# A change to a kernel

A Trainium2 kernel in raw Bass. Each change is traced through the code before it is run; then its result is given, and at the end why.

## The inputs

From the reference program:

~~~python
kernel_name = 'mk_gnn_resnorm_d1_gnn_r8_b0dc7f'
_drawn_inputs = setup_inputs
def setup_inputs(seed: int=0):
    np.random.seed(seed)
    _w = jnp.asarray
    def _rec_inputs():
        import jax
        import jax.numpy as jnp
        _gk = jax.random.key(seed)
        x = -0.000202 + 1 * jax.random.normal(jax.random.fold_in(_gk, 1), (12500, 64), jnp.float32)
        src = jax.random.randint(jax.random.fold_in(_gk, 2), (200000,), 0, 12500, jnp.int32)
        dst = jax.random.randint(jax.random.fold_in(_gk, 3), (200000,), 0, 12500, jnp.int32)
        _o = jnp.argsort(dst, stable=True)
        src = src[_o]
        dst = dst[_o]
        return (x, src, dst)
    x, src, dst = _rec_inputs()
    def _L0_gnn_setup():
        import jax, jax.numpy as jnp
        import numpy as np
        N_NODES = 12500
        N_EDGES = 150000
        HID = 64
        N_LAYERS = 3
        GAMMA = -0.45
        ZETA = 1.05
        key = jax.random.key(seed)
        ks = jax.random.split(key, 8)
        s = 0.05
        return {'features': jax.random.normal(ks[0], (N_NODES, HID), jnp.float32), 'nb_W': jax.random.normal(ks[1], (N_LAYERS, HID, HID), jnp.float32) * s, 'nb_b': jnp.zeros((N_LAYERS, HID), jnp.float32), 'self_W': jax.random.normal(ks[2], (N_LAYERS, HID, HID), jnp.float32) * s, 'self_b': jnp.zeros((N_LAYERS, HID), jnp.float32), 'att1_W': jax.random.normal(ks[3], (N_LAYERS, 2 * HID, HID), jnp.float32) * s, 'att1_b': jnp.zeros((N_LAYERS, HID), jnp.float32), 'att2_W': jax.random.normal(ks[4], (N_LAYERS, HID, 1), jnp.float32) * s, 'att2_b': jnp.zeros((N_LAYERS, 1), jnp.float32), 'row': jax.random.randint(ks[5], (N_EDGES,), 0, N_NODES, jnp.int32), 'col': jax.random.randint(ks[6], (N_EDGES,), 0, N_NODES, jnp.int32)}
    _L0_gnn_all = _L0_gnn_setup()
    _L0_gnn_in = {k: v for k, v in _L0_gnn_all.items() if k in ('nb_W', 'nb_b', 'self_W', 'self_b', 'att1_W', 'att1_b', 'att2_W', 'att2_b')}
    del _L0_gnn_all
    return {'x': x, 'src': src, 'dst': dst, 'L0_gnn_nb_W': _L0_gnn_in['nb_W'], 'L0_gnn_nb_b': _L0_gnn_in['nb_b'], 'L0_gnn_self_W': _L0_gnn_in['self_W'], 'L0_gnn_self_b': _L0_gnn_in['self_b'], 'L0_gnn_att1_W': _L0_gnn_in['att1_W'], 'L0_gnn_att1_b': _L0_gnn_in['att1_b'], 'L0_gnn_att2_W': _L0_gnn_in['att2_W'], 'L0_gnn_att2_b': _L0_gnn_in['att2_b']}
def setup_inputs(seed=0):
    import zlib
    import numpy as np
    out = dict(_drawn_inputs(seed))
    spreads = {'L0_gnn_nb_b': (0.0, 0.8),
     'L0_gnn_self_b': (0.0, 0.8),
     'L0_gnn_att1_b': (0.0, 0.8),
     'L0_gnn_att2_b': (0.0, 0.8)}
    factors = {'L0_gnn_nb_W': 8.0, 'L0_gnn_self_W': 8.0, 'L0_gnn_att1_W': 8.0, 'L0_gnn_att2_W': 8.0}
    for name, (base, spread) in spreads.items():
        noise = np.random.default_rng([zlib.crc32(name.encode()), seed]).standard_normal(out[name].shape)
        drawn = base * np.exp(spread * noise) if base else spread * noise
        out[name] = jnp.asarray(drawn.astype(out[name].dtype))
    for name, factor in factors.items():
        out[name] = (out[name] * factor).astype(out[name].dtype)
    return out
~~~

## The kernel

This version passes the check below. Parts that the changes do not touch are left out, as marked.

~~~python
import math
from contextlib import ExitStack
import concourse.bass as bass
from concourse import mybir
F32 = mybir.dt.float32
BF16 = mybir.dt.bfloat16
I32 = mybir.dt.int32
ALU = mybir.AluOpType
ACT = mybir.ActivationFunctionType
AX = mybir.AxisListType
ds = bass.ds
GAMMA, ZETA = -0.45, 1.05
PARTS = 128
def ceil_div(a, b):
    return -(-a // b)
class Steps:
    def __init__(self, sem, base=0):
        self.sem, self.base, self.n = sem, base, 0
    def mark(self, instruction):
        self.n += 1
        return instruction.then_inc(self.sem, 1)
    def wait(self, engine):
        engine.wait_ge(self.sem, self.base + self.n)
def build(nc, x, src, dst, nb_W, nb_b, self_W, self_b, att1_W, att1_b, att2_W, att2_b, out):
    NODES, HID = x.shape
    EDGES = src.shape[0]
    LAYERS = nb_W.shape[0]
    U = 8
    GRP = 4
    BLOCKS = ceil_div(NODES, PARTS)
    NODE_STEPS = ceil_div(BLOCKS, 2 * GRP)
    NB = NODE_STEPS * 2 * GRP
    FULL = NODES // PARTS
    LAST = NODES - FULL * PARTS
    EC = EDGES // PARTS
    EREST = EDGES - EC * PARTS
    SORT_STEPS = ceil_div(EC + (EREST > 0), 2 * U)
    ECP = SORT_STEPS * 2 * U
    EMPTY = ECP * PARTS - EDGES
    TILES = ceil_div(EDGES + BLOCKS * PARTS, 8 * U * PARTS) * 8 * U
    A_STEPS = TILES // (2 * U)
    QUADS = TILES // (4 * U)
    K_STEPS = 3 * QUADS
    B_BODIES = QUADS // 2
    AHEAD = 8 * U
    COL_GROUPS = ceil_div(TILES + AHEAD, PARTS)
    SLOTS = max(TILES, ceil_div(EDGES + (BLOCKS + 1) * PARTS + EMPTY, PARTS))
    NONE = BLOCKS + 1
    TABLE = NB * PARTS
    def look_step(b, i):
        return b * 8 + (4 * (i // 3) + i % 3)
    ctx = ExitStack()
    with ctx:
        def sb(name, shape, dt):
            return ctx.enter_context(nc.sbuf_tensor(name, shape, dt))
        def sem(name):
            return ctx.enter_context(nc.semaphore(name))
        def two(name):
            return [sem(f"{name}{h}") for h in range(2)]
        slot_table = nc.dram_tensor("slot_table", (PARTS * SLOTS, 2), I32, kind="Internal").ap()
        qx_table = nc.dram_tensor("qx_table", (TABLE, 2 * HID), F32, kind="Internal").ap()
        y_table = nc.dram_tensor("y_table", (TABLE, HID), F32, kind="Internal").ap()
        kept_x = nc.dram_tensor("kept_x", (3 * QUADS * PARTS, U * HID), F32, kind="Internal").ap()
        col_rows = nc.dram_tensor("col_rows", (COL_GROUPS * PARTS, PARTS), BF16, kind="Internal").ap()
# ... lines 65 to 67 left out
        iota_f = sb("iota_f", [PARTS, PARTS], F32)
# ... lines 69 to 71 left out
        after = sb("after", [PARTS, PARTS], BF16)
        before_f = sb("before_f", [PARTS, PARTS], F32)
        ident_b = sb("ident_b", [PARTS, PARTS], BF16)
        ident_f = sb("ident_f", [PARTS, PARTS], F32)
        zeros_b = sb("zeros_b", [PARTS, 512], BF16)
        ones_f = sb("ones_f", [PARTS, 1], F32)
        real_b = sb("real_b", [PARTS, 1], BF16)
        real_t = sb("real_t", [PARTS, 1], F32)
        eps = sb("eps", [PARTS, 1], F32)
        x_cur = sb("x_cur", [PARTS, NB, HID], F32)
        total = sb("total", [PARTS, NB, HID], F32)
        acc = sb("acc", [PARTS, NB + U, HID], F32)
# ... lines 84 to 88 left out
        stat = sb("stat", [PARTS, 4, NB], F32)
# ... lines 90 to 99 left out
        bucket = p3[:, 8 * ECP:9 * ECP]
        acc_flat = acc[:, :, :].rearrange("p b d -> p (b d)")
        slots_in = acc_flat[:, 0:2 * SLOTS].bitcast(I32).rearrange("p (c w) -> p c w", w=2)
        started = acc_flat[:, 2 * SLOTS:2 * SLOTS + 256].bitcast(BF16)
        counts = acc_flat[:, 2 * SLOTS + 256:2 * SLOTS + 256 + PARTS]
        lane_hits = acc_flat[:, 2 * SLOTS + 384:2 * SLOTS + 384 + ECP // 2].bitcast(BF16)
        col_lo = p3[:, 0:COL_GROUPS * PARTS]
        col_turned = p3[:, COL_GROUPS * PARTS:2 * COL_GROUPS * PARTS].rearrange("p (i e) -> p i e", e=PARTS)
        col_tmp = x_cur[:, :, :].rearrange("p b d -> p (b d)")[:, 0:TILES].bitcast(I32)
# ... lines 109 to 120 left out
        def ring(name, shape, dt):
            return [sb(f"{name}{h}", shape, dt) for h in range(2)]
# ... lines 123 to 136 left out
        def in_p3(shape, dt):
            n = math.prod(shape) * (2 if dt == F32 else 1)
            flat = p3[:, taken[0]:taken[0] + n]
            taken[0] += n
            flat = flat.bitcast(F32) if dt == F32 else flat
            return flat.rearrange("p (k m) -> p k m", m=shape[1])
# ... lines 143 to 151 left out
        cnt = sb("cnt", [PARTS, 4], F32)
        cnt_i = sb("cnt_i", [PARTS, 2], I32)
        cnt_w = sb("cnt_w", [PARTS, PARTS], F32)
        bank = [ctx.enter_context(nc.psum_tensor(f"bank{i}", [PARTS, 512], F32)) for i in range(8)]
# ... lines 156 to 162 left out
        pool_go, pe_go, dve_go, sp_go = sem("pool_go"), sem("pe_go"), sem("dve_go"), sem("sp_go")
        s_iota, s_const, s_open, s_fillsrc, s_fill = (
            sem("s_iota"), sem("s_const"), sem("s_open"), sem("s_fillsrc"), sem("s_fill"))
        s_edges_in = sem("s_edges_in")
        s_chain, s_count = sem("s_chain"), sem("s_count")
        s_hist, s_tiles, s_starts, s_blk, s_blkuse = (
            sem("s_hist"), sem("s_tiles"), sem("s_starts"), sem("s_blk"), sem("s_blkuse"))
        s_pay, s_onehot, s_rank, s_pick, s_rest, s_idx, s_scat = (
            two("s_pay"), two("s_onehot"), two("s_rank"), two("s_pick"), two("s_rest"), two("s_idx"), two("s_scat"))
        s_slot = sem("s_slot")
        s_back, s_edges = sem("s_back"), sem("s_edges")
# ... lines 174 to 182 left out
        m_rows, m_ch, m_sqrt, m_d, m_y, m_yst = (
            sem("m_rows"), sem("m_ch"), sem("m_sqrt"), sem("m_d"), sem("m_y"), sem("m_yst"))
# ... lines 185 to 187 left out
            sem("k_onehot"), sem("k_rows"), sem("k_sel"), sem("k_wt"), sem("k_w"), sem("k_xs"), sem("g_xs"),
            two("k_acc"))
        l_end = sem("l_end")
        f_ch, f_sqrt, f_out, f_done = sem("f_ch"), sem("f_sqrt"), sem("f_out"), sem("f_done")
        ROW_LOADS = 16 * (1 + (EREST > 0))
        loads = [0]
        GOT = 16 * U
        def summed(l, b, i):
            c = i % 3
            return k_o[c], l * (QUADS + (c == 2)) + (b * 2 + (i // 3 + 1 + (c == 2)))
        def joined(l, b, i):
            h = i % 2
            return k_acc[h], l * (K_STEPS // 2 + h) + (b * 3 + (i // 2 + 1 + h))
        block = ctx.enter_context(nc.Block())
        @block.sync
        def _(sp):
            def load(to, of):
                loads[0] += 16
                sp.dma_start(to, of).then_inc(s_load, 16)
# ... lines 207 to 254 left out
                def load_columns(c, at):
                    sp.dma_start(k_cols[c], col_rows[ds(at, U), :].rearrange("t e -> (t e)")
                                 .partition_broadcast(PARTS).rearrange("p (t e) -> p t e", e=PARTS)).then_inc(k_colin[c], 16)
# ... lines 258 to 267 left out
                        sp.sem_inc(sp_go, 1)
                        sp.dma_start(k_x[i % 3][:, :, :], kept_x[ds((b * 6 + i) * PARTS, PARTS), :]
                                     .rearrange("p (k d) -> p k d", k=U)).then_inc(k_xin[i % 3], 16)
            sp.wait_ge(f_out, 1)
            sp.dma_start(out[0:FULL * PARTS, :].rearrange("(b p) d -> p b d", p=PARTS),
                         total[:, 0:FULL, :]).then_inc(f_done, 16)
            if LAST:
                sp.dma_start(out[FULL * PARTS:NODES, :], total[0:LAST, FULL, :]).then_inc(f_done, 16)
            sp.wait_ge(f_done, 16 * (1 + (LAST > 0)))
        @block.gpsimd
        def _(pool):
            pool.iota(iota_i[:, :], [[1, PARTS]], base=0, channel_multiplier=0).then_inc(s_iota, 1)
            pool.iota(part_i[:, :], [[0, 1]], base=0, channel_multiplier=1).then_inc(s_iota, 1)
            pool.wait_ge(s_fill, 16)
            with pool.Fori(0, SORT_STEPS) as g:
                for h in range(2):
                    pool.wait_ge(s_pay[h], g + 1)
                    pool.wait_ge(s_idx[h], g + 1)
                    pool.sem_inc(pool_go, 1)
                    for k in range(U):
                        pool.indirect_dma_start(
                            slot_table, bass.IndirectOffsetOnAxis(ap=index[h][:, k:k + 1], axis=0),
                            pay[h][:, k, :], None).then_inc(s_scat[h], 16)
            with pool.Fori(0, LAYERS) as l:
                pool.wait_ge(n_cur, l + 1)
                pool.sem_inc(pool_go, 1)
                with pool.Fori(0, NODE_STEPS) as b:
                    n = l * NODE_STEPS + b
                    for h in range(2):
                        pool.wait_ge(n_xt[h], n)
                        pool.sem_inc(pool_go, 1)
                        pool.tensor_copy(x_step[h][:, :, :],
                                         x_cur[:, ds((b * 2 + h) * GRP, GRP), :]).then_inc(n_x[h], 1)
                for h in range(2):
                    pool.wait_ge(n_qst[h], (l + 1) * (16 * NODE_STEPS))
                pool.wait_ge(n_xst, (l + 1) * 16)
                pool.sem_inc(pool_go, 1)
                with pool.Fori(0, QUADS) as b:
                    for j in range(4):
                        h = j % 2
                        g = l * A_STEPS + (b * 2 + j // 2)
                        pool.wait_ge(a_idx[h], l * (A_STEPS + 1) + (b * 2 + (j // 2 + 1)))
                        pool.wait_ge(a_add[h], g)
                        if j != 1:
                            pool.wait_ge(a_kept[h], (g if h == 0 else l * QUADS + b + 1) * 16)
                        pool.sem_inc(pool_go, 1)
                        for k in range(U):
                            pool.indirect_dma_start(
                                got[h][:, k, :], None, qx_table,
                                bass.IndirectOffsetOnAxis(ap=index[h][:, k:k + 1], axis=0)
                            ).then_inc(a_got[h], 16)
                for h in range(2):
                    pool.wait_ge(a_kept[h], (l + 1) * (16 * [2 * QUADS, QUADS][h]))
                pool.wait_ge(m_yst, (l + 1) * 16)
                pool.sem_inc(pool_go, 1)
                with pool.Fori(0, B_BODIES) as b:
                    for j in range(2):
                        pool.wait_ge(g_idx[j], l * (B_BODIES + 1) + b + 1)
                        pool.wait_ge(g_o[j], l * B_BODIES + b)
                        pool.sem_inc(pool_go, 1)
                        for k in range(U):
                            pool.indirect_dma_start(
                                got[j][:, k, 0:HID], None, y_table,
                                bass.IndirectOffsetOnAxis(ap=index[j][:, k:k + 1], axis=0)
                            ).then_inc(g_got[j], 16)
        @block.tensor
        def _(pe):
            mm = nc.tensor.matmul
            turn = nc.tensor.transpose
            def plus(to, lhsT, rhs):
                return mm(to, lhsT, rhs, start=False, stop=True, skip_group_check=True)
            pe.wait_ge(s_const, 1)
            pe.wait_ge(s_count, BLOCKS)
            mm(bank[5][:, 0:1], counts, ones_f[:, :], start=True, stop=True).then_inc(s_hist, 1)
            pe.wait_ge(s_tiles, 1)
            mm(bank[7][:, 0:1], before_f[:, :], cnt[:, 1:2], start=True, stop=True).then_inc(s_starts, 1)
            mm(bank_s[:, 0:PARTS], cnt_w[:, :], before_f[:, :], start=True, stop=True, skip_group_check=True)
            with pe.Fori(0, SORT_STEPS) as g:
                for h in range(2):
                    pe.wait_ge(s_onehot[h], g + 1)
                    for k in range(U):
                        plus(bank_s[:, 0:PARTS], upto[:, :], onehot[h][:, k, :]).then_inc(s_rank[h], 1)
                        pe.wait_ge(s_pick[h], g * U + (k + 1))
                        plus(bank_s[:, 0:PARTS], after[:, :], onehot[h][:, k, :]).then_inc(s_rest[h], 1)
# ... lines 352 to 411 left out
                def pick_rows(j, k):
                    pe.wait_ge(k_onehot, l * (K_STEPS + 2) + k + 1)
                    for q in range(2):
                        if not isinstance(k, int):
                            pe.wait_ge(k_sel, l * (2 * (K_STEPS + 1)) + (k - 2) * 2 + (q + 1))
                        for i in range(U // 2):
                            for s in range(3):
                                last = mm(bank_d[j][q][:, i, 0:NB], onehot_t[j][:, q * (U // 2) + i, :],
                                          d3[:, s, :], start=(s == 0), stop=(s == 2))
                        last.then_inc(k_rows, 1)
                def sum_edges(to, hot, rows, at, ready, half):
                    mm(to[:, :], zeros_b[:, 0:PARTS], zeros_b[:, :], start=True, stop=True, skip_group_check=True)
                    for k in range(U):
                        if k % (U // 2) == 0:
                            pe.wait_ge(ready, half + (k // (U // 2) + 1))
                        last = plus(to[:, ds(at[k], HID)], hot[:, k, :], rows[:, k, 0:HID])
                    return last
                def spots(at):
                    pe.load(blk, spot_of[0:1, ds(at, U)])
                    return [pe.snap(r, min_val=0, max_val=(U - 1) * HID) for r in blk]
# ... lines 432 to 453 left out
        def _(act):
            a = nc.scalar
            act.wait_ge(s_edges_in, 1)
            with act.Fori(0, SORT_STEPS) as g:
                for h in range(2):
                    act.wait_ge(s_scat[h], g * GOT)
                    a.copy(pay[h][:, :, :], payload[:, ds((g * 2 + h) * U, U), :]).then_inc(s_pay[h], 1)
            for i in range(COL_GROUPS):
                act.wait_ge(t_turn, i + 1)
                a.copy(col_turned[:, i, :], bank_t[i % 2][:, 0, :]).then_inc(t_copy, 1)
            act.wait_ge(s_edges, 1)
            with act.Fori(0, LAYERS) as l:
                with act.Fori(0, NODE_STEPS) as b:
                    n = l * NODE_STEPS + b
                    for h in range(2):
                        act.wait_ge(n_xt[h], n + 1)
                        a.copy(x_t[h], bank[h][0:HID, :]).then_inc(n_xtc[h], 1)
                    for h in range(2):
                        act.wait_ge(n_f[h], n + 1)
                        act.wait_ge(n_pq[h], n)
                        a.activation(f_t[h], bank[2 + h][:, :], ACT.Relu, bias=bias_cur[:, :]).then_inc(n_fc[h], 1)
                for h in range(2):
                    act.wait_ge(g_idx[h], l * (B_BODIES + 1))
                    a.copy(index[h][:, :], col_id[:, h * U:(h + 1) * U]).then_inc(a_idx[h], 1)
                def spread_turned(h, used):
                    act.wait_ge(a_tr[h], used + 1)
                    act.wait_ge(a_p[h], used)
                    a.copy(onehot_t[h][:, :, :], bank_t[h]).then_inc(a_trc[h], 1)
                spread_turned(0, l * (A_STEPS + 1))
                with act.Fori(0, A_STEPS) as b:
                    g = l * A_STEPS + b
                    for h in range(2):
                        spread_turned(1 - h, [g, l * (A_STEPS + 1) + b + 1][h])
                        act.wait_ge(a_sum[h], g + 1)
                        a.activation(small[h][:, 1, :], small[h][:, 7, :], ACT.Exp, scale=-1.0).then_inc(a_sig[h], 1)
                        act.wait_ge(a_got[h], (g + 1) * GOT)
                        a.copy(index[h][:, :], col_id[:, ds((b * 2 + 2 + h) * U, U)]).then_inc(a_idx[h], 1)
                act.wait_ge(m_ch, l * 8 + 2)
                a.activation(stat[:, 0, :], rows_sum[:, :], ACT.Sqrt).then_inc(m_sqrt, 1)
                for j in range(2):
                    act.wait_ge(a_idx[j], (l + 1) * (A_STEPS + 1))
                    a.copy(index[j][:, :], col_id[:, (4 * j + 3) * U:(4 * j + 4) * U]).then_inc(g_idx[j], 1)
                def scale_rows(rows, by, signal):
                    for k in range(U):
                        last = a.activation(rows[:, k, 0:HID], rows[:, k, 0:HID], ACT.Copy, scale=by(k))
                        if k % (U // 2) == U // 2 - 1:
                            last.then_inc(signal, 1)
                with act.Fori(0, B_BODIES) as b:
                    for i in range(6):
                        act.wait_ge(k_xin[i % 3], (l * QUADS + (b * 2 + (i // 3 + 1))) * 16)
                        act.wait_ge(k_wt, l * (K_STEPS + 1) + b * 6 + (i + 1))
                        scale_rows(k_x[i % 3], lambda k: k_weight[i % 2][:, 1, k:k + 1], k_xs)
                        if i % 3 != 1:
                            continue
                        j = i // 3
                        act.wait_ge(g_got[j], (l * B_BODIES + b + 1) * GOT)
                        scale_rows(got[j], lambda k: mask[:, ds((b * 8 + (4 * j + 3)) * U + k, 1)], g_xs)
                        a.copy(index[j][:, :], col_id[:, ds((b * 8 + (4 * j + 11)) * U, U)]).then_inc(g_idx[j], 1)
            act.wait_ge(f_ch, 5)
            a.activation(stat[:, 2, :], stat[:, 1, :], ACT.Sqrt, bias=eps[:, :], scale=1.0 / HID).then_inc(f_sqrt, 1)
        @block.vector
        def _(dve):
            v = nc.vector
            c = Steps(s_chain)
            shift = PARTS.bit_length() - 1
            def link(instruction, steps=None):
                (steps or c).mark(instruction)
                (steps or c).wait(dve)
            v.memset(row_in[:, EC:ECP], NONE * PARTS)
            v.memset(col_in[:, EC:ECP], 0)
            v.memset(total[:, FULL:NB, :], 0.0)
            v.memset(a1_all[:, :, :], 0.0).then_inc(s_open, 1)
            v.memset(slots_in[:, :, 0], PARTS)
            v.memset(slots_in[:, :, 1], 0).then_inc(s_fillsrc, 1)
            v.memset(zeros_b[:, :], 0.0)
            v.memset(ones_f[:, :], 1.0)
            v.memset(eps[:, :], 1e-5)
            v.memset(counts, 0.0)
            for edges in (row_lo, col_hi, col_id, mask):
                v.memset(edges[:, TILES:TILES + AHEAD], 0)
            dve.wait_ge(s_iota, 2)
            v.tensor_copy(iota_b[:, :], iota_i[:, :])
            v.tensor_copy(iota_f[:, :], iota_i[:, :])
            link(v.tensor_copy(part_f[:, :], part_i[:, :]))
            v.tensor_scalar(upto[:, :], iota_f[:, :], part_f[:, :], None, ALU.is_ge)
            v.tensor_scalar(after[:, :], iota_f[:, :], part_f[:, :], None, ALU.is_lt)
            v.tensor_scalar(before_f[:, :], iota_f[:, :], part_f[:, :], None, ALU.is_gt)
            v.tensor_scalar(ident_b[:, :], iota_f[:, :], part_f[:, :], None, ALU.is_equal)
            v.tensor_scalar(ident_f[:, :], iota_f[:, :], part_f[:, :], None, ALU.is_equal)
            link(v.tensor_scalar(real_t[:, :], part_f[:, :], 0.5, None, ALU.is_gt))
            v.scalar_tensor_tensor(out=real_b[:, :], in0=part_f[:, :], scalar=float(BLOCKS) - 0.5,
                                   in1=real_t[:, :], op0=ALU.is_lt, op1=ALU.mult).then_inc(s_const, 1)
            dve.wait_ge(s_rows, ROW_LOADS)
            v.tensor_scalar(payload[:, :, 0], row_in, PARTS - 1, None, ALU.bitwise_and)
            link(v.tensor_scalar(row_in, row_in, shift, None, ALU.logical_shift_right))
            link(v.tensor_copy(bucket, row_in))
            with dve.Fori(0, BLOCKS) as b:
                v.tensor_scalar(lane_hits, bucket, iota_f[:, ds(b, 1)], 0.0, ALU.is_equal, ALU.add,
                                accum_out=counts[:, ds(b, 1)]).then_inc(s_count, 1)
                dve.wait_ge(s_count, b + 1)
            dve.wait_ge(s_load, loads[0])
            v.tensor_copy(payload[:, :, 1], col_in)
            link(v.tensor_scalar(row_in, row_in, NONE, None, ALU.is_equal))
            v.scalar_tensor_tensor(out=payload[:, :, 0], in0=row_in, scalar=float(PARTS), in1=payload[:, :, 0],
                                   op0=ALU.mult, op1=ALU.add).then_inc(s_edges_in, 1)
            dve.wait_ge(s_hist, 1)
            link(v.tensor_scalar(cnt_i[:, 0:1], bank[5][:, 0:1], float(PARTS - 1), None, ALU.add))
            link(v.tensor_scalar(cnt_i[:, 1:2], cnt_i[:, 0:1], shift, None, ALU.logical_shift_right))
            link(v.tensor_scalar(cnt[:, 1:2], cnt_i[:, 1:2], 1.0, None, ALU.max))
            link(v.tensor_scalar(cnt[:, 2:3], cnt[:, 1:2], float(PARTS), None, ALU.mult))
            v.tensor_copy(cnt_w[:, :], cnt[:, 2:3].to_broadcast([PARTS, PARTS])).then_inc(s_tiles, 1)
            def build_onehot(to, of):
                wide = [PARTS, U, PARTS]
                return v.tensor_tensor(to[:, :, :], iota_b[:, :].unsqueeze(1).to_broadcast(wide),
                                       of.unsqueeze(2).to_broadcast(wide), ALU.is_equal)
# ... lines 569 to 589 left out
            for n, at in enumerate(range(0, TILES, 512)):
                w = min(512, TILES - at)
                for q in range(0, w, PARTS):
                    m = min(PARTS, w - q)
                    last = v.tensor_scalar(started[:, q:q + m], iota_f[:, 0:m], float(at + q), cnt[:, 3:4],
                                           ALU.add, ALU.is_ge)
                last.then_inc(s_blk, 1)
                dve.wait_ge(s_blkuse, n + 1)
                link(v.tensor_copy(block_of[0:1, at:at + w], bank[5][0:1, 0:w]))
# ... lines 599 to 601 left out
            spots = spot_of[0:1, :].rearrange("p (t k) -> p t k", k=U)
            link(v.tensor_tensor(spots, by_step, by_step[:, :, 0:1].to_broadcast(steps_wide), ALU.subtract))
            link(v.tensor_scalar(spot_of[0:1, :], spot_of[0:1, :], float(HID), None, ALU.mult))
            link(v.tensor_scalar(total[:, :, :], total[:, :, :], 2.0, None, ALU.mult))
            dve.wait_ge(s_back, 16)
            slot_col = slots_in[:, 0:TILES, 1]
            v.tensor_copy(row_lo[:, 0:TILES], slots_in[:, 0:TILES, 0])
# ... lines 609 to 612 left out
            link(v.tensor_copy(col_hi[:, 0:TILES], col_tmp))
            link(v.scalar_tensor_tensor(out=col_id[:, 0:TILES], in0=col_id[:, 0:TILES], scalar=float(NB),
                                        in1=col_tmp, op0=ALU.mult, op1=ALU.add))
            v.tensor_scalar(x_cur[:, :, :], total[:, :, :], 0.5, None, ALU.mult).then_inc(s_edges, 1)
            dve.wait_ge(s_edges, 1)
            dve.wait_ge(t_table, 16)
            k_blk, g_blk = dve.alloc_register("k_blk"), dve.alloc_register("g_blk")
            with dve.Fori(0, LAYERS) as l:
                for cur, every in ((w_cur, w_all), (a1_cur, a1_all), (b1_cur, b1_all), (a2_cur, a2_all)):
                    v.tensor_copy(cur[:, :], every[:, ds(l, 1), :].rearrange("p o d -> p (o d)"))
                v.tensor_copy(bias_cur[:, :], bias_all[:, ds(l, 1)])
                v.tensor_copy(b2_cur[:, :], b2_all[:, ds(l, 1)]).then_inc(n_cur, 1)
                dve.wait_ge(n_cur, l + 1)
                dve.sem_inc(dve_go, 1)
                with dve.Fori(0, NODE_STEPS) as b:
                    n = l * NODE_STEPS + b
                    for h in range(2):
# ... lines 630 to 642 left out
                        e.mark(v.tensor_tensor(part[:, :, 2, :], rest[h][:, 1], part[:, :, 1, :], ALU.subtract))
                def spread_onehot(h, at, freed):
                    dve.wait_ge(a_row[h], freed)
                    build_onehot(onehot[h], row_lo[:, ds(at, U)]).then_inc(a_onehot[h], 1)
                spread_onehot(0, 0, l * A_STEPS)
                with dve.Fori(0, A_STEPS) as b:
                    g = l * A_STEPS + b
                    for h in range(2):
                        at = (b * 2 + h) * U
# ... lines 652 to 671 left out
                        link(v.tensor_tensor(sm[:, 4, :], sm[:, 3, :], m3[:, :, 0], ALU.subtract), e)
                        link(v.tensor_copy(m3[:, :, 1], sm[:, 4, :]), e)
                        v.tensor_tensor(m3[:, :, 2], sm[:, 4, :], m3[:, :, 1], ALU.subtract).then_inc(a_m3[h], 1)
                e = Steps(m_ch, l * 8)
                dve.wait_ge(m_rows, l + 1)
                sums = bank_r[:, 0:4 * NB].rearrange("p (b s) -> p b s", s=4)
                link(v.tensor_reduce(rows_sum[:, :], sums[:, :, 0:3], AX.X, ALU.add), e)
# ... lines 679 to 682 left out
                d_wide = d_node[:, :].unsqueeze(2).to_broadcast([PARTS, NB, HID])
                v.tensor_tensor(x_cur[:, :, :], x_cur[:, :, :], d_wide, ALU.mult).then_inc(m_y, 1)
                link(v.tensor_copy(d3[:, 0, :], d_node[:, :]), e)
                link(v.tensor_tensor(stat[:, 2, :], d_node[:, :], d3[:, 0, :], ALU.subtract), e)
                link(v.tensor_copy(d3[:, 1, :], stat[:, 2, :]), e)
                v.tensor_tensor(d3[:, 2, :], stat[:, 2, :], d3[:, 1, :], ALU.subtract).then_inc(m_d, 1)
                e.mark(v.memset(acc[:, :, :], 0.0))
                def look_onehot(c, j, k, turn):
                    dve.wait_ge(k_colin[c], turn * 16)
                    if not isinstance(k, int):
                        dve.wait_ge(k_rows, l * (2 * (K_STEPS + 2)) + (k - 1) * 2)
                    v.tensor_scalar(onehot_t[j][:, :, :], k_cols[c], part_f[:, :], None,
                                    ALU.is_equal).then_inc(k_onehot, 1)
                def look_up(j, k, at):
                    for q in range(2):
                        dve.wait_ge(k_rows, l * (2 * (K_STEPS + 2)) + k * 2 + (q + 1))
                        if q == 0 and not isinstance(k, int):
                            dve.wait_ge(k_sel, l * (2 * (K_STEPS + 1)) + k * 2)
                        for i in range(q * (U // 2), (q + 1) * (U // 2)):
                            last = v.scalar_tensor_tensor(
                                out=picked[:, i, :], in0=iota_b[:, 0:NB], scalar=col_hi[:, ds(at + i, 1)],
                                in1=bank_d[j][q][:, i % (U // 2), 0:NB], op0=ALU.is_equal, op1=ALU.mult,
                                accum_out=k_weight[j][:, 0, i:i + 1])
                        last.then_inc(k_sel, 1)
                    dve.wait_ge(k_sel, l * (2 * (K_STEPS + 1)) + k * 2 + 2)
                    v.tensor_tensor(k_weight[j][:, 1, :], k_weight[j][:, 0, :], mask[:, ds(at, U)],
                                    ALU.mult).then_inc(k_wt, 1)
                def join(blk, sums):
                    first = dve.snap(blk, min_val=0, max_val=BLOCKS - 1)
                    some = acc[:, ds(first, U), :].rearrange("p b d -> p (b d)")
                    return v.tensor_tensor(some, some, sums[:, :], ALU.add)
                def join_last(b, i):
                    if i % 3 == 0:
                        dve.wait_ge(g_acc, l * QUADS + (b * 2 + i // 3))
                    dve.wait_ge(*joined(l, b, i - 2))
                    dve.wait_ge(*summed(l, b, i - 1))
                    join(k_blk, bank[1 + (i - 1) % 2]).then_inc(k_acc[(i - 1) % 2], 1)
                for i in range(2):
                    look_onehot(i, i, i, l * (2 * B_BODIES + 1) + 1)
                look_up(0, 0, 0)
                build_onehot(k_hot[0], row_lo[:, 0:U]).then_inc(k_w, 1)
                e.wait(dve)
                dve.sem_inc(dve_go, 1)
                dve.load(k_blk, block_of[0:1, 0:1])
                with dve.Fori(0, B_BODIES) as b:
                    for i in range(6):
# ... lines 729 to 741 left out
                        if i % 3 == 2:
                            dve.load(g_blk, block_of[0:1, ds(at_g, 1)])
                            dve.wait_ge(*joined(l, b, i - 1))
                            dve.wait_ge(g_o[i // 3], l * B_BODIES + b + 1)
                            join(g_blk, bank[3]).then_inc(g_acc, 1)
                join_last(B_BODIES, 0)
                dve.wait_ge(*joined(l, B_BODIES, -1))
                dve.wait_ge(k_rows, (l + 1) * (2 * (K_STEPS + 2)))
                dve.wait_ge(m_yst, (l + 1) * 16)
                v.tensor_tensor(x_cur[:, :, :], acc[:, 0:NB, :], d_wide, ALU.mult).then_inc(l_end, 1)
                dve.wait_ge(l_end, l * 2 + 1)
                v.tensor_tensor(total[:, :, :], total[:, :, :], x_cur[:, :, :], ALU.add).then_inc(l_end, 1)
                dve.wait_ge(l_end, l * 2 + 2)
            e = Steps(f_ch)
            wide = [PARTS, NB, HID]
            link(v.tensor_reduce(stat[:, 0, :], total[:, :, :], AX.X, ALU.add), e)
            link(v.tensor_scalar(stat[:, 3, :], stat[:, 0, :], 1.0 / HID, None, ALU.mult), e)
            link(v.tensor_tensor(total[:, :, :], total[:, :, :], stat[:, 3, :].unsqueeze(2).to_broadcast(wide),
                                 ALU.subtract), e)
            link(v.tensor_tensor(acc[:, 0:NB, :], total[:, :, :], total[:, :, :], ALU.mult), e)
            link(v.tensor_reduce(stat[:, 1, :], acc[:, 0:NB, :], AX.X, ALU.add), e)
            dve.wait_ge(f_sqrt, 1)
            link(v.reciprocal(stat[:, 0, :], stat[:, 2, :]), e)
            v.tensor_tensor(total[:, :, :], total[:, :, :], stat[:, 0, :].unsqueeze(2).to_broadcast(wide),
                            ALU.mult).then_inc(f_out, 1)
NAMES = {"x": "x", "src": "src", "dst": "dst", "L0_gnn_nb_W": "nb_W", "L0_gnn_nb_b": "nb_b",
         "L0_gnn_self_W": "self_W", "L0_gnn_self_b": "self_b", "L0_gnn_att1_W": "att1_W",
         "L0_gnn_att1_b": "att1_b", "L0_gnn_att2_W": "att2_W", "L0_gnn_att2_b": "att2_b"}
def kernel(**inputs):
# ... lines 771 to 775 left out
    for name, arg in NAMES.items():
        a = np.ascontiguousarray(inputs[name])
        arrays[f"in_{arg}"] = a
        args[arg] = nc.dram_tensor(f"in_{arg}", a.shape, mybir.dt.from_np(a.dtype), kind="ExternalInput").ap()
    shape = inputs["x"].shape
    args["out"] = nc.dram_tensor("out_0", shape, F32, kind="ExternalOutput").ap()
# ... lines 782 to 785 left out
~~~

## The check

Each version is built for the chip and then run in the instruction-level simulator with its race detector on. The run must end, and the outputs must be finite and agree with the reference within bounds. A version can fail by a data race, a semaphore race, a deadlock, NaN or inf, wrong values, a read of memory that it has not written, or a refusal by the build. The simulator fills memory that was never written with NaN and refuses most reads of bytes that still belong to an earlier tile. The race detector takes semaphore waits and drains, with what follows from them, as order. Queue order serves between TensorE's matmuls and transposes, except in the row-tile case below; on another engine it does not order a compute instruction's write after an earlier compute instruction's read, whatever the distance. It also counts as data races, when nothing orders them, two engines on one PSUM bank and 32-partition quadrant, reads included; two matmuls from different row tiles of one tiling mode into one bank and quadrant; and two Pool instructions in which different Q7 cores both read or both write the same 16 partitions, the cores being counted from each operand's start partition. A wait on an engine's compute instruction covers its earlier compute instructions. Most reads of SBUF or PSUM bytes last written under another tensor's name are refused, padding included.

## Change 1, to the kernel above

~~~diff
--- before.py
+++ after.py
@@ -30,6 +30,7 @@
     BLOCKS = ceil_div(NODES, PARTS)
     NODE_STEPS = ceil_div(BLOCKS, 2 * GRP)
     NB = NODE_STEPS * 2 * GRP
+    PIECES = 8 if NB % 8 == 0 else 2
     FULL = NODES // PARTS
     LAST = NODES - FULL * PARTS
     EC = EDGES // PARTS
@@ -46,6 +47,7 @@
     COL_GROUPS = ceil_div(TILES + AHEAD, PARTS)
     SLOTS = max(TILES, ceil_div(EDGES + (BLOCKS + 1) * PARTS + EMPTY, PARTS))
     NONE = BLOCKS + 1
+    HIST_STEPS = ceil_div(BLOCKS, 2)
     TABLE = NB * PARTS
     def look_step(b, i):
         return b * 8 + (4 * (i // 3) + i % 3)
@@ -74,7 +76,6 @@
         ident_b = sb("ident_b", [PARTS, PARTS], BF16)
         ident_f = sb("ident_f", [PARTS, PARTS], F32)
         zeros_b = sb("zeros_b", [PARTS, 512], BF16)
-        ones_f = sb("ones_f", [PARTS, 1], F32)
         real_b = sb("real_b", [PARTS, 1], BF16)
         real_t = sb("real_t", [PARTS, 1], F32)
         eps = sb("eps", [PARTS, 1], F32)
@@ -101,8 +102,10 @@
         acc_flat = acc[:, :, :].rearrange("p b d -> p (b d)")
         slots_in = acc_flat[:, 0:2 * SLOTS].bitcast(I32).rearrange("p (c w) -> p c w", w=2)
         started = acc_flat[:, 2 * SLOTS:2 * SLOTS + 256].bitcast(BF16)
-        counts = acc_flat[:, 2 * SLOTS + 256:2 * SLOTS + 256 + PARTS]
-        lane_hits = acc_flat[:, 2 * SLOTS + 384:2 * SLOTS + 384 + ECP // 2].bitcast(BF16)
+        down = acc_flat[:, 2 * SLOTS + 256:2 * SLOTS + 256 + PARTS]
+        band = acc_flat[:, 2 * SLOTS + 384:2 * SLOTS + 384 + PARTS].bitcast(BF16)
+        hits = [acc_flat[:, 2 * SLOTS + 512 + h * ECP // 2:2 * SLOTS + 512 + (h + 1) * ECP // 2].bitcast(BF16)
+                for h in range(2)]
         col_lo = p3[:, 0:COL_GROUPS * PARTS]
         col_turned = p3[:, COL_GROUPS * PARTS:2 * COL_GROUPS * PARTS].rearrange("p (i e) -> p i e", e=PARTS)
         col_tmp = x_cur[:, :, :].rearrange("p b d -> p (b d)")[:, 0:TILES].bitcast(I32)
@@ -164,7 +167,7 @@
         s_iota, s_const, s_open, s_fillsrc, s_fill = (
             sem("s_iota"), sem("s_const"), sem("s_open"), sem("s_fillsrc"), sem("s_fill"))
         s_edges_in = sem("s_edges_in")
-        s_chain, s_count = sem("s_chain"), sem("s_count")
+        s_chain, s_hits, s_hitsum = sem("s_chain"), two("s_hits"), two("s_hitsum")
         s_hist, s_tiles, s_starts, s_blk, s_blkuse = (
             sem("s_hist"), sem("s_tiles"), sem("s_starts"), sem("s_blk"), sem("s_blkuse"))
         s_pay, s_onehot, s_rank, s_pick, s_rest, s_idx, s_scat = (
@@ -188,10 +191,13 @@
             sem("k_onehot"), sem("k_rows"), sem("k_sel"), sem("k_wt"), sem("k_w"), sem("k_xs"), sem("g_xs"),
             two("k_acc"))
         l_end = sem("l_end")
-        f_ch, f_sqrt, f_out, f_done = sem("f_ch"), sem("f_sqrt"), sem("f_out"), sem("f_done")
+        f_ch, f_mid, f_sq, f_var, f_sqrt, f_out, f_done = (
+            sem("f_ch"), sem("f_mid"), sem("f_sq"), sem("f_var"), sem("f_sqrt"), sem("f_out"), sem("f_done"))
         ROW_LOADS = 16 * (1 + (EREST > 0))
         loads = [0]
         GOT = 16 * U
+        def piece(c):
+            return slice(c * (NB // PIECES), (c + 1) * (NB // PIECES))
         def summed(l, b, i):
             c = i % 3
             return k_o[c], l * (QUADS + (c == 2)) + (b * 2 + (i // 3 + 1 + (c == 2)))
@@ -268,12 +274,18 @@
                         sp.sem_inc(sp_go, 1)
                         sp.dma_start(k_x[i % 3][:, :, :], kept_x[ds((b * 6 + i) * PARTS, PARTS), :]
                                      .rearrange("p (k d) -> p k d", k=U)).then_inc(k_xin[i % 3], 16)
-            sp.wait_ge(f_out, 1)
-            sp.dma_start(out[0:FULL * PARTS, :].rearrange("(b p) d -> p b d", p=PARTS),
-                         total[:, 0:FULL, :]).then_inc(f_done, 16)
-            if LAST:
-                sp.dma_start(out[FULL * PARTS:NODES, :], total[0:LAST, FULL, :]).then_inc(f_done, 16)
-            sp.wait_ge(f_done, 16 * (1 + (LAST > 0)))
+            done = 0
+            for c in range(PIECES):
+                first, end = piece(c).start, min(piece(c).stop, FULL)
+                sp.wait_ge(f_out, c + 1)
+                if first < end:
+                    sp.dma_start(out[first * PARTS:end * PARTS, :].rearrange("(b p) d -> p b d", p=PARTS),
+                                 total[:, first:end, :]).then_inc(f_done, 16)
+                    done += 16
+                if LAST and piece(c).start <= FULL < piece(c).stop:
+                    sp.dma_start(out[FULL * PARTS:NODES, :], total[0:LAST, FULL, :]).then_inc(f_done, 16)
+                    done += 16
+            sp.wait_ge(f_done, done)
         @block.gpsimd
         def _(pool):
             pool.iota(iota_i[:, :], [[1, PARTS]], base=0, channel_multiplier=0).then_inc(s_iota, 1)
@@ -337,8 +349,16 @@
             def plus(to, lhsT, rhs):
                 return mm(to, lhsT, rhs, start=False, stop=True, skip_group_check=True)
             pe.wait_ge(s_const, 1)
-            pe.wait_ge(s_count, BLOCKS)
-            mm(bank[5][:, 0:1], counts, ones_f[:, :], start=True, stop=True).then_inc(s_hist, 1)
+            mm(bank[5][:, :], zeros_b[:, 0:PARTS], zeros_b[:, :], start=True, stop=True, skip_group_check=True)
+            with pe.Fori(0, HIST_STEPS) as b:
+                for h in range(2):
+                    pe.wait_ge(s_hits[h], b + 1)
+                    for at in range(0, ECP, 512):
+                        w = min(512, ECP - at)
+                        last = plus(bank[5][:, 0:w], band[:, ds(b * 2 + (PARTS - 2 * HIST_STEPS + h), PARTS)],
+                                    hits[h][:, at:at + w])
+                    last.then_inc(s_hitsum[h], 1)
+            plus(bank[5][:, 0:8], zeros_b[:, 0:PARTS], zeros_b[:, 0:8]).then_inc(s_hist, 1)
             pe.wait_ge(s_tiles, 1)
             mm(bank[7][:, 0:1], before_f[:, :], cnt[:, 1:2], start=True, stop=True).then_inc(s_starts, 1)
             mm(bank_s[:, 0:PARTS], cnt_w[:, :], before_f[:, :], start=True, stop=True, skip_group_check=True)
@@ -488,7 +508,7 @@
                         a.activation(small[h][:, 1, :], small[h][:, 7, :], ACT.Exp, scale=-1.0).then_inc(a_sig[h], 1)
                         act.wait_ge(a_got[h], (g + 1) * GOT)
                         a.copy(index[h][:, :], col_id[:, ds((b * 2 + 2 + h) * U, U)]).then_inc(a_idx[h], 1)
-                act.wait_ge(m_ch, l * 8 + 2)
+                act.wait_ge(m_ch, l * 7 + 2)
                 a.activation(stat[:, 0, :], rows_sum[:, :], ACT.Sqrt).then_inc(m_sqrt, 1)
                 for j in range(2):
                     act.wait_ge(a_idx[j], (l + 1) * (A_STEPS + 1))
@@ -509,8 +529,13 @@
                         act.wait_ge(g_got[j], (l * B_BODIES + b + 1) * GOT)
                         scale_rows(got[j], lambda k: mask[:, ds((b * 8 + (4 * j + 3)) * U + k, 1)], g_xs)
                         a.copy(index[j][:, :], col_id[:, ds((b * 8 + (4 * j + 11)) * U, U)]).then_inc(g_idx[j], 1)
-            act.wait_ge(f_ch, 5)
-            a.activation(stat[:, 2, :], stat[:, 1, :], ACT.Sqrt, bias=eps[:, :], scale=1.0 / HID).then_inc(f_sqrt, 1)
+            for c in range(PIECES):
+                some = piece(c)
+                act.wait_ge(f_mid, c + 1)
+                a.activation(acc[:, some, :], total[:, some, :], ACT.Square).then_inc(f_sq, 1)
+                act.wait_ge(f_var, c + 1)
+                a.activation(stat[:, 2, some], stat[:, 1, some], ACT.Sqrt, bias=eps[:, :],
+                             scale=1.0 / HID).then_inc(f_sqrt, 1)
         @block.vector
         def _(dve):
             v = nc.vector
@@ -526,15 +551,17 @@
             v.memset(slots_in[:, :, 0], PARTS)
             v.memset(slots_in[:, :, 1], 0).then_inc(s_fillsrc, 1)
             v.memset(zeros_b[:, :], 0.0)
-            v.memset(ones_f[:, :], 1.0)
             v.memset(eps[:, :], 1e-5)
-            v.memset(counts, 0.0)
+            v.memset(band[:, 0:PARTS - 1], 0.0)
+            v.memset(band[:, PARTS - 1:PARTS], 1.0)
+            v.memset(band[:, PARTS:2 * PARTS], 0.0)
             for edges in (row_lo, col_hi, col_id, mask):
                 v.memset(edges[:, TILES:TILES + AHEAD], 0)
             dve.wait_ge(s_iota, 2)
             v.tensor_copy(iota_b[:, :], iota_i[:, :])
             v.tensor_copy(iota_f[:, :], iota_i[:, :])
             link(v.tensor_copy(part_f[:, :], part_i[:, :]))
+            v.tensor_scalar(down, iota_f[:, :], -1.0, float(PARTS - 1), ALU.mult, ALU.add)
             v.tensor_scalar(upto[:, :], iota_f[:, :], part_f[:, :], None, ALU.is_ge)
             v.tensor_scalar(after[:, :], iota_f[:, :], part_f[:, :], None, ALU.is_lt)
             v.tensor_scalar(before_f[:, :], iota_f[:, :], part_f[:, :], None, ALU.is_gt)
@@ -547,17 +574,19 @@
             v.tensor_scalar(payload[:, :, 0], row_in, PARTS - 1, None, ALU.bitwise_and)
             link(v.tensor_scalar(row_in, row_in, shift, None, ALU.logical_shift_right))
             link(v.tensor_copy(bucket, row_in))
-            with dve.Fori(0, BLOCKS) as b:
-                v.tensor_scalar(lane_hits, bucket, iota_f[:, ds(b, 1)], 0.0, ALU.is_equal, ALU.add,
-                                accum_out=counts[:, ds(b, 1)]).then_inc(s_count, 1)
-                dve.wait_ge(s_count, b + 1)
+            with dve.Fori(0, HIST_STEPS) as b:
+                for h in range(2):
+                    dve.wait_ge(s_hitsum[h], b)
+                    v.tensor_scalar(hits[h], bucket, down[:, ds(b * 2 + (PARTS - 2 * HIST_STEPS + h), 1)], None,
+                                    ALU.is_equal).then_inc(s_hits[h], 1)
             dve.wait_ge(s_load, loads[0])
             v.tensor_copy(payload[:, :, 1], col_in)
             link(v.tensor_scalar(row_in, row_in, NONE, None, ALU.is_equal))
             v.scalar_tensor_tensor(out=payload[:, :, 0], in0=row_in, scalar=float(PARTS), in1=payload[:, :, 0],
                                    op0=ALU.mult, op1=ALU.add).then_inc(s_edges_in, 1)
             dve.wait_ge(s_hist, 1)
-            link(v.tensor_scalar(cnt_i[:, 0:1], bank[5][:, 0:1], float(PARTS - 1), None, ALU.add))
+            link(v.tensor_reduce(cnt[:, 0:1], bank[5][:, :], AX.X, ALU.add))
+            link(v.tensor_scalar(cnt_i[:, 0:1], cnt[:, 0:1], float(PARTS - 1), None, ALU.add))
             link(v.tensor_scalar(cnt_i[:, 1:2], cnt_i[:, 0:1], shift, None, ALU.logical_shift_right))
             link(v.tensor_scalar(cnt[:, 1:2], cnt_i[:, 1:2], 1.0, None, ALU.max))
             link(v.tensor_scalar(cnt[:, 2:3], cnt[:, 1:2], float(PARTS), None, ALU.mult))
@@ -602,7 +631,6 @@
             spots = spot_of[0:1, :].rearrange("p (t k) -> p t k", k=U)
             link(v.tensor_tensor(spots, by_step, by_step[:, :, 0:1].to_broadcast(steps_wide), ALU.subtract))
             link(v.tensor_scalar(spot_of[0:1, :], spot_of[0:1, :], float(HID), None, ALU.mult))
-            link(v.tensor_scalar(total[:, :, :], total[:, :, :], 2.0, None, ALU.mult))
             dve.wait_ge(s_back, 16)
             slot_col = slots_in[:, 0:TILES, 1]
             v.tensor_copy(row_lo[:, 0:TILES], slots_in[:, 0:TILES, 0])
@@ -613,7 +641,7 @@
             link(v.tensor_copy(col_hi[:, 0:TILES], col_tmp))
             link(v.scalar_tensor_tensor(out=col_id[:, 0:TILES], in0=col_id[:, 0:TILES], scalar=float(NB),
                                         in1=col_tmp, op0=ALU.mult, op1=ALU.add))
-            v.tensor_scalar(x_cur[:, :, :], total[:, :, :], 0.5, None, ALU.mult).then_inc(s_edges, 1)
+            v.tensor_copy(x_cur[:, :, :], total[:, :, :]).then_inc(s_edges, 1)
             dve.wait_ge(s_edges, 1)
             dve.wait_ge(t_table, 16)
             k_blk, g_blk = dve.alloc_register("k_blk"), dve.alloc_register("g_blk")
@@ -623,7 +651,7 @@
                 v.tensor_copy(bias_cur[:, :], bias_all[:, ds(l, 1)])
                 v.tensor_copy(b2_cur[:, :], b2_all[:, ds(l, 1)]).then_inc(n_cur, 1)
                 dve.wait_ge(n_cur, l + 1)
-                dve.sem_inc(dve_go, 1)
+                v.tensor_tensor(total[:, :, :], total[:, :, :], x_cur[:, :, :], ALU.add).then_inc(l_end, 1)
                 with dve.Fori(0, NODE_STEPS) as b:
                     n = l * NODE_STEPS + b
                     for h in range(2):
@@ -645,6 +673,7 @@
                     dve.wait_ge(a_row[h], freed)
                     build_onehot(onehot[h], row_lo[:, ds(at, U)]).then_inc(a_onehot[h], 1)
                 spread_onehot(0, 0, l * A_STEPS)
+                v.memset(acc[:, :, :], 0.0).then_inc(l_end, 1)
                 with dve.Fori(0, A_STEPS) as b:
                     g = l * A_STEPS + b
                     for h in range(2):
@@ -672,7 +701,7 @@
                         link(v.tensor_tensor(sm[:, 4, :], sm[:, 3, :], m3[:, :, 0], ALU.subtract), e)
                         link(v.tensor_copy(m3[:, :, 1], sm[:, 4, :]), e)
                         v.tensor_tensor(m3[:, :, 2], sm[:, 4, :], m3[:, :, 1], ALU.subtract).then_inc(a_m3[h], 1)
-                e = Steps(m_ch, l * 8)
+                e = Steps(m_ch, l * 7)
                 dve.wait_ge(m_rows, l + 1)
                 sums = bank_r[:, 0:4 * NB].rearrange("p (b s) -> p b s", s=4)
                 link(v.tensor_reduce(rows_sum[:, :], sums[:, :, 0:3], AX.X, ALU.add), e)
@@ -686,7 +715,6 @@
                 link(v.tensor_tensor(stat[:, 2, :], d_node[:, :], d3[:, 0, :], ALU.subtract), e)
                 link(v.tensor_copy(d3[:, 1, :], stat[:, 2, :]), e)
                 v.tensor_tensor(d3[:, 2, :], stat[:, 2, :], d3[:, 1, :], ALU.subtract).then_inc(m_d, 1)
-                e.mark(v.memset(acc[:, :, :], 0.0))
                 def look_onehot(c, j, k, turn):
                     dve.wait_ge(k_colin[c], turn * 16)
                     if not isinstance(k, int):
@@ -721,7 +749,7 @@
                     look_onehot(i, i, i, l * (2 * B_BODIES + 1) + 1)
                 look_up(0, 0, 0)
                 build_onehot(k_hot[0], row_lo[:, 0:U]).then_inc(k_w, 1)
-                e.wait(dve)
+                dve.wait_ge(l_end, l * 3 + 2)
                 dve.sem_inc(dve_go, 1)
                 dve.load(k_blk, block_of[0:1, 0:1])
                 with dve.Fori(0, B_BODIES) as b:
@@ -749,21 +777,25 @@
                 dve.wait_ge(k_rows, (l + 1) * (2 * (K_STEPS + 2)))
                 dve.wait_ge(m_yst, (l + 1) * 16)
                 v.tensor_tensor(x_cur[:, :, :], acc[:, 0:NB, :], d_wide, ALU.mult).then_inc(l_end, 1)
-                dve.wait_ge(l_end, l * 2 + 1)
-                v.tensor_tensor(total[:, :, :], total[:, :, :], x_cur[:, :, :], ALU.add).then_inc(l_end, 1)
-                dve.wait_ge(l_end, l * 2 + 2)
+                dve.wait_ge(l_end, l * 3 + 3)
             e = Steps(f_ch)
-            wide = [PARTS, NB, HID]
-            link(v.tensor_reduce(stat[:, 0, :], total[:, :, :], AX.X, ALU.add), e)
-            link(v.tensor_scalar(stat[:, 3, :], stat[:, 0, :], 1.0 / HID, None, ALU.mult), e)
-            link(v.tensor_tensor(total[:, :, :], total[:, :, :], stat[:, 3, :].unsqueeze(2).to_broadcast(wide),
-                                 ALU.subtract), e)
-            link(v.tensor_tensor(acc[:, 0:NB, :], total[:, :, :], total[:, :, :], ALU.mult), e)
-            link(v.tensor_reduce(stat[:, 1, :], acc[:, 0:NB, :], AX.X, ALU.add), e)
-            dve.wait_ge(f_sqrt, 1)
-            link(v.reciprocal(stat[:, 0, :], stat[:, 2, :]), e)
-            v.tensor_tensor(total[:, :, :], total[:, :, :], stat[:, 0, :].unsqueeze(2).to_broadcast(wide),
-                            ALU.mult).then_inc(f_out, 1)
+            wide = [PARTS, NB // PIECES, HID]
+            for c in range(PIECES + 1):
+                if c < PIECES:
+                    some = piece(c)
+                    mean = stat[:, 3, some].unsqueeze(2).to_broadcast(wide)
+                    link(v.tensor_tensor(total[:, some, :], total[:, some, :], x_cur[:, some, :], ALU.add), e)
+                    link(v.tensor_reduce(stat[:, 0, some], total[:, some, :], AX.X, ALU.add), e)
+                    link(v.tensor_scalar(stat[:, 3, some], stat[:, 0, some], 1.0 / HID, None, ALU.mult), e)
+                    v.tensor_tensor(total[:, some, :], total[:, some, :], mean, ALU.subtract).then_inc(f_mid, 1)
+                if c > 0:
+                    some = piece(c - 1)
+                    scale = stat[:, 0, some].unsqueeze(2).to_broadcast(wide)
+                    dve.wait_ge(f_sq, c)
+                    v.tensor_reduce(stat[:, 1, some], acc[:, some, :], AX.X, ALU.add).then_inc(f_var, 1)
+                    dve.wait_ge(f_sqrt, c)
+                    link(v.reciprocal(stat[:, 0, some], stat[:, 2, some]), e)
+                    v.tensor_tensor(total[:, some, :], total[:, some, :], scale, ALU.mult).then_inc(f_out, 1)
 NAMES = {"x": "x", "src": "src", "dst": "dst", "L0_gnn_nb_W": "nb_W", "L0_gnn_nb_b": "nb_b",
          "L0_gnn_self_W": "self_W", "L0_gnn_self_b": "self_b", "L0_gnn_att1_W": "att1_W",
          "L0_gnn_att1_b": "att1_b", "L0_gnn_att2_W": "att2_W", "L0_gnn_att2_b": "att2_b"}
~~~

### Trace

1. The diff, in order.
 - New constants `PIECES` and `HIST_STEPS`. `ones_f` goes.
 - `counts` and `lane_hits` (views of `acc`) become `down`, `band` and `hits[0..1]`.
 - `s_count` becomes `s_hits`, `s_hitsum`. `f_mid`, `f_sq`, `f_var` and the helper `piece` are new.
 - SP stores the output in pieces behind `f_out`.
 - PE accumulates the histogram into `bank[5]`.
 - ACT: the `m_ch` base becomes `l * 7`, and the tail runs Square and Sqrt by pieces.
 - DVE: memsets of `band`, `down`, the hit loop, and a `tensor_reduce` of `bank[5]` into `cnt[:, 0:1]`.
 - DVE: doubling and halving of `total` removed; the residual add moves to the layer start; the `acc` memset moves before the A loop; `l_end` has base `l * 3`.
 - DVE: the final normalisation is pipelined by pieces.

2. Shapes. NODES 12500 gives BLOCKS 98, NODE_STEPS 13, NB 104, PIECES 8 of 13 blocks, FULL 97, LAST 84. EC is 1562, EREST 64, SORT_STEPS 98, ECP 1568. EMPTY is 704. TILES is 1664 and SLOTS is ceil(213376/128) = 1667. `acc` holds 112*64 = 7168 fp32 columns. `slots_in` takes 0:3334, `started` 3334:3590, `down` 3590:3718, `band` 3718:3846, `hits[0]` 3846:4630, `hits[1]` 4630:5414. Nothing overlaps and 5414 is below 7168. In bf16, `band` is 256 wide and each `hits` is 1568 wide.

3. Is every byte of these views written before its read? `band` is set at 0:127, 127:128 and 128:256. `down` is written after `link(v.tensor_copy(part_f...))`, whose wait covers `iota_f`. `s_const` is raised by a later DVE instruction, so PE's wait covers `band` and `zeros_b`. `hits[h]` is written full width from `bucket`, after `s_rows` and a link. All are views of the tensor `acc`, so the name agrees.

4. Does the index give the right count? The offset is `b*2 + 30 + h`. Trip 0 gives 30 and 31, trip 24 gives 78 and 79, trip 48 gives 126 and 127. At offset o the single 1 of `band` (column 127) is output row 127-o, and `down[o]` is 127-o. Offset 30 compares with bucket 97 and adds to row 97; offset 127 serves bucket 0. Rows 0..97 are each served once. Padding has bucket 99, never compared, as in the old loop to 97. The highest slice is 127+128 = 255, within 256. Bucket values and 0/1 hits are exact in bf16.

5. PSUM bits in `bank[5]`. The zero matmul with `start=True` writes all 512 columns and 128 partitions, so it clears and then sets the bits everywhere. The chunks at 0, 512, 1024 and 1536 have widths 512, 512, 512, 32 and fold onto columns from 0. With `start=False` each adds where the bit is set, as the Trainium skill's PSUM page states. DVE's reduce over 512 columns gives the total, exact in fp32. Adding 127 gives the old `cnt_i[:, 0:1]`. A single matmul output stays in one bank, and lhsT/rhs are both bf16 in SBUF.

6. Handshake. DVE waits `s_hitsum[h] >= b`, writes, and raises `s_hits[h]` to b+1; PE waits b+1, reads, and raises `s_hitsum[h]`. Trip 0 passes at 0; trip 48 needs 48 and leaves 49. Each semaphore has one incrementing engine. PE then issues a zero `plus` raising `s_hist`; the Trainium skill's TensorE page says matmuls complete in program order, so DVE's `s_hist` wait covers all matmuls before its read. PE next writes `bank[7]` after `s_tiles`, which follows DVE's linked read.

7. The removed `s_count` waits also closed the DVE loop. Could the following instructions collide with the last hit instructions? They write `payload` and `row_in`; the hits read `bucket` and `down`. `row_in` was already read by the linked copy into `bucket`. Any later reuse of that area stands behind links and `s_hist`. No pair remains.

8. Values of `total`. Before: doubled once, then each layer's result added at the layer's end. Now: layer 0 adds x_cur = x giving 2x, layer 1 adds x1, layer 2 adds x2, and the tail adds x3. The sum and its order are the same. The copy to `x_cur` follows the link on the last reader of `col_tmp`, and `s_load` was already waited for.

9. Layer-start add against other users. Pool reads `x_cur` too, read against read. The next `x_cur` write is the multiplication by `d_wide`, behind `m_ch` links raised by later DVE instructions; those waits cover the add's read. The previous `x_cur` write is covered by `dve.wait_ge(s_edges, 1)` in layer 0 and by `dve.wait_ge(l_end, l * 3 + 3)` in layers 1 and 2. The removed `dve_go` increment stood between the `n_cur` wait and the loop; a real instruction now stands there.

10. `l_end` counts. Layer l raises it three times: add, memset, `x_cur`. Layer 0 waits 2 and 3, layer 1 waits 5 and 6, layer 2 waits 8 and 9. DVE alone raises it in the printed lines. `m_ch` had 8 marks including the memset; three after `d_node` plus the first leave three in the omitted lines 679 to 682, so 7 without the memset. ACT's +2 falls before both.

11. The earlier `acc` memset. In layer 0 it could hit live setup data: `slots_in` reads precede the awaited `s_edges`; `started` reads by PE end with `s_blkuse`; `hits` and `band` reads end with `s_hist`. In layers 1 and 2 the last reader of `acc` is the `x_cur` product, awaited through `l_end`. The first join follows `dve.wait_ge(l_end, l * 3 + 2)`. No printed A-phase line uses `acc`; the omitted view declarations are not guessed at.

12. What else did `e.wait(dve)` cover? The `d3` write has its own `m_d`, and DVE's later `k_sel` waits cover every earlier DVE instruction. Nothing is exposed.

13. Tail, pieces 0, 3 and 7. c=0: linked add, sum, mean, then subtract raises `f_mid` to 1. ACT waits 1, squares into `acc[:, 0:13]`, raises `f_sq` to 1. At c=1 DVE raises `f_mid` to 2, waits `f_sq` 1, reduces and raises `f_var` to 1, waits `f_sqrt` 1, takes the linked reciprocal, multiplies. At c=4 the same serves piece 3 with 4. At c=8 no new piece exists; `f_sq` 8 implies the subtract of piece 7, since ACT waited for `f_mid` 8. DVE is one piece ahead, so no wait cycle forms.

14. Tail memory. The reciprocal overwrites `stat[:, 0, some]`, read by the linked mean step. ACT reads `total` for Square; the rescale follows `f_sq`. `eps` is long written. `acc` was last read before `l_end` 9, known to ACT through `f_mid`. Square on fp32 SBUF is an ordinary activation.

15. Stores. Piece c covers blocks 13c to 13c+13; piece 7 covers 91:97 plus the 84-row remainder at block 97. That is nine DMAs, `done` = 144, waited for once in full. Later DVE writes go to other pieces.

16. Resources. SBUF only loses `ones_f`. Semaphores grow by six; the full count is partly left out.

17. Weighing. No fault follows from the printed lines. The riskiest access is the early `acc` memset over setup views, closed by `s_hist`, `s_blkuse` and `s_edges`; next is the accumulation in `bank[5]`, closed by the zeroing matmul. The forecast is that it runs to the end with matching values; hidden views of `acc` are the residual risk.

Verdict before the run: it passes the check (chance of passing: 88 in 100).

### Result

The version passed the check.

## Why change 1 passed

A near version deadlocked:

~~~text
DeadlockException: Deadlock detected!
simulate(): machine quiescent with 8 timeline(s) still parked — deadlock:
  Core 0: DVE waits for an instruction of its own.
  The program has branches, so an instruction said to be still to come may never run.
  Core 0: DVE is stuck at I-3742 (TensorScalarPtr, kernel.py:708): m_ch (Sem187) is 8 and must be >= 9. DVE I-3736 (TensorReduce, kernel.py:707) adds 1 on each pass of its loop, and DVE is stuck in that loop at I-3742; 6 more instructions would add to it.
[cut]
~~~

From that version to this one:

~~~diff
--- before.py
+++ after.py
@@ -509,5 +509,5 @@
                         act.wait_ge(a_got[h], (g + 1) * GOT)
                         a.copy(index[h][:, :], col_id[:, ds((b * 2 + 2 + h) * U, U)]).then_inc(a_idx[h], 1)
-                act.wait_ge(m_ch, l * 8 + 2)
+                act.wait_ge(m_ch, l * 7 + 2)
                 a.activation(stat[:, 0, :], rows_sum[:, :], ACT.Sqrt).then_inc(m_sqrt, 1)
                 for j in range(2):
@@ -702,5 +702,5 @@
                         link(v.tensor_copy(m3[:, :, 1], sm[:, 4, :]), e)
                         v.tensor_tensor(m3[:, :, 2], sm[:, 4, :], m3[:, :, 1], ALU.subtract).then_inc(a_m3[h], 1)
-                e = Steps(m_ch, l * 8)
+                e = Steps(m_ch, l * 7)
                 dve.wait_ge(m_rows, l + 1)
                 sums = bank_r[:, 0:4 * NB].rearrange("p (b s) -> p b s", s=4)
~~~

The place most likely to break is the count on `m_ch`. The change removes `e.mark(v.memset(acc[:, :, :], 0.0))`, one of the marks that `Steps(m_ch, ...)` counts in each layer. The memset now raises `l_end` instead. Eight marks a layer become seven, so every base computed from the layer number must follow: `e = Steps(m_ch, l * 7)` on DVE and `act.wait_ge(m_ch, l * 7 + 2)` on ACT.

The near version kept `l * 8` in both. Layer 0 passes, since the base is 0, and leaves `m_ch` at 7. In layer 1 the first link, the reduce into `rows_sum`, raises it to 8, while its wait asks for 8 + 1 = 9. The message says this: `m_ch` "is 8 and must be >= 9", with DVE waiting for an instruction of its own. The reduce it names is the one just issued, and the six further instructions are the layer's other marks, behind the wait. With base 7 the same wait asks for 8 and is met.

The rule comes from the code: `wait` compares with `self.base + self.n`, so the base must equal the marks made in earlier layers.

The moved work keeps its own order through `dve.wait_ge(l_end, l * 3 + 2)` before the joins and `l * 3 + 3` at the layer's end, three increments a layer.

The trace in hindsight. The forecast was right. Step 10 decided it: it counted seven `m_ch` marks without the memset and three `l_end` increments a layer. Step 10 inferred three marks in left-out lines from the passing constant 8; the message's 1 reduce plus "6 more instructions" confirms seven. Step 11 left open hidden views of `acc`, on left-out lines; the simulator run reports no race on them. The same run settles the `bank[5]` accumulation and the piecewise tail for the simulator only; a chip run is not run.

To carry over. When a change removes or moves an instruction that marks a counted semaphore inside a loop, recount the marks per pass and check every base and wait target derived from the loop index, on each engine, in the second pass, because the first pass has base 0.
